# A change to a kernel

A Trainium2 kernel in raw Bass. Each change is traced through the code before it is run; then its result is given, and at the end why.

## The inputs

From the reference program:

~~~python
kernel_name = 'mk_vit_tower_d1_tok_img1024_r4_2f1231'
~~~

The reference program's inputs, by name, type and shape:

~~~text
x: float32 [16, 3, 96, 96]
L0_tok_W: float32 [256, 768]
L0_tok_b: float32 [256]
L0_tok_cls_token: float32 [1, 1, 256]
L0_tok_pos_embedding: float32 [1, 37, 256]
L0_attn_Wq: float32 [256, 1024]
L0_attn_Wk: float32 [256, 512]
L0_attn_Wv: float32 [256, 512]
L0_attn_Wo: float32 [1024, 256]
L0_ffn_shared_up: float32 [2, 128, 256]
L0_ffn_shared_down: float32 [2, 256, 128]
L0_ffn_routed_up: float32 [16, 128, 256]
L0_ffn_routed_down: float32 [16, 256, 128]
L0_ffn_router_w: float32 [16, 256]
~~~

## The kernel

This version passes the check below. Parts that the changes do not touch are left out, as marked.

~~~python
from contextlib import ExitStack
import concourse.bass as bass
from concourse import mybir
F32 = mybir.dt.float32
F32R = mybir.dt.float32r
BF16 = mybir.dt.bfloat16
ALU = mybir.AluOpType
ACT = mybir.ActivationFunctionType
AX_X = mybir.AxisListType.X
P = 128
IMAGES, PATCHES, TOKENS = 16, 36, 37
HALVES = 2
HT = IMAGES // HALVES * TOKENS
T = IMAGES * TOKENS
GROUPS = (3, 3, 2)
NG = HALVES * len(GROUPS)
GN = [g * TOKENS for g in GROUPS] * HALVES
G0 = [sum(GN[:g]) for g in range(NG)]
GMAX = max(GN)
TILES = -(-T // P)
TN = [min(P, T - i * P) for i in range(TILES)]
HID = 256
KH = HID // P
KP = 3 * 16 * 16 // P
D = 128
NH, NKV = 8, 4
ROPED = NH + NKV
QUAD = 4
# ... lines 29 to 35 stand in the diff
PADS = 4
MASKED = -1.0e30
EPS = 1e-5
QKV = (NH + 2 * NKV) * D
CHUNK = 512
SCALE = float(D) ** -0.5
def build(nc, xT, wpT, aux_w, aux_sel, w_qkv, w_o, w_ffn, w_r, cos_t, sin_t, ident_in, mask_in, gate_rows, out):
    outer = ExitStack()
    with outer:
        def sb(name, shape, dt=F32, scope=outer):
            return scope.enter_context(nc.sbuf_tensor(name, shape, dt))
        def sem(name):
            return outer.enter_context(nc.semaphore(name))
        aux_sb = sb("aux_sb", [P, HID])
        aux_parts = sb("aux_parts", [P, HID], F32R)
        aux_high = sb("aux_high", [P, HID], F32R)
        auxs_sb = sb("auxs_sb", [P, TOKENS])
        aux_pick = sb("aux_pick", [P, T], F32R)
        ident = sb("ident", [P, P])
        zeros = sb("zeros", [P, CHUNK], BF16)
# ... lines 56 to 60 left out
        wo_hi = sb("wo_hi", [P, NH, HID], F32R)
        wo_lo = sb("wo_lo", [P, NH, HID], F32R)
        wr_sb = sb("wr_sb", [P, KH, NROUTED])
        h = sb("h", [P, TILES, HID])
        hn = sb("hn", [P, 2, HID])
        hnT = sb("hnT", [P, KH, T])
        hnT_hi = sb("hnT_hi", [P, KH, T], F32R)
        hnT_lo = sb("hnT_lo", [P, KH, T], F32R)
        v_sb = sb("v_sb", [P, NG, NKV * D])
        stats = sb("stats", [P, 2 * TILES, 6])
        mv = sb("mv", [P, 2 * TILES, 2])
# ... lines 72 to 78 stand in the diff
        ssum = sb("ssum", [GMAX, NG, NH])
        sinv = sb("sinv", [GMAX, NG, NH])
        rmax = sb("rmax", [P, TILES])
        rsum = sb("rsum", [P, TILES])
        rinv = sb("rinv", [P, TILES])
        rlog = sb("rlog", [P, TILES, NROUTED])
# ... lines 85 to 88 left out
        gateT = sb("gateT", [NROUTED, T])
        early = ExitStack()
        x_sb = sb("x_sb", [P, KP, T], F32, early)
        wp_sb = sb("wp_sb", [P, KP, HID], F32, early)
        early.close()
        spread = ExitStack()
        gates = sb("gates", [P, NROUTED, T], F32, spread)
        spread.close()
        late = ExitStack()
        heads_hi = sb("heads_hi", [P, NH, T], F32R, late)
        heads_lo = sb("heads_lo", [P, NH, T], F32R, late)
        att = ExitStack()
# ... lines 101 to 112 stand in the diff
        wo_sb = sb("wo_sb", [P, NH, HID], F32, unsplit)
        unsplit.close()
        probs = sb("probs", [GMAX, 2, NH, GMAX], F32, att)
        probsT = sb("probsT", [GMAX, 2, NH, GMAX], F32, att)
        att.close()
        ffn = ExitStack()
# ... lines 119 to 124 left out
        yT = sb("yT", [P, KH, T], F32, ffn)
        ffn.close()
        late.close()
        bank = [outer.enter_context(nc.psum_tensor(f"bank{n}", [P, CHUNK], F32)) for n in range(8)]
        l_x = [sem(f"l_x{k}") for k in range(3)]
        l_later_x = [sem(f"l_later_x{n}") for n in range(3)]
        l_wp = [sem(f"l_wp{k}") for k in range(3)]
        l_aux = sem("l_aux")
        l_const = sem("l_const")
        l_qkv = [sem(f"l_qkv{c}") for c in range(QKV // CHUNK)]
        l_rope = sem("l_rope")
        l_wo = sem("l_wo")
# ... lines 137 to 141 left out
        c_pick = sem("c_pick")
        c_aux_high = sem("c_aux_high")
        c_aux = sem("c_aux")
        c_made = sem("c_made")
        qkv_hi_made = sem("qkv_hi_made")
        qkv_lo_made = sem("qkv_lo_made")
# ... lines 148 to 157 stand in the diff
        mv_made = sem("mv_made")
# ... lines 159 to 165 stand in the diff
        hnT_turned = sem("hnT_turned")
        hnT_kept = sem("hnT_kept")
        hi_made = sem("hi_made")
        lo_made = sem("lo_made")
        qk_made = sem("qk_made")
        qk_swapped = sem("qk_swapped")
# ... lines 172 to 174 left out
        v_made = sem("v_made")
# ... lines 176 to 214 left out
        y1_kept = sem("y1_kept")
        y_turned = sem("y_turned")
        out_made = sem("out_made")
        EXPERT_LOADS = [(a, a + 3) for a in range(0, NEXP, 3)]
        CHUNK_LOADS = [(0, 1), (1, 3), (3, KP)]
        GATE_LOADS = [(0, 1), (1, 2), (2, 4), (4, 10), (10, NROUTED)]
# ... lines 221 to 228 stand in the diff
            return 4 + n % 4 if n < ROPED else 4 + n % 2
        def rope_before(n):
            if n < ROPED:
                return n - 4 if n >= 4 else None
            return max(m for m in range(n) if rope_bank(m) == rope_bank(n))
        def tile(i):
            return slice(i * P, i * P + TN[i])
        def group(g):
            return slice(G0[g], G0[g] + GN[g])
        def half(b):
            return slice(b * HT, (b + 1) * HT)
        def tiles_with(t):
            return -(-t // P)
        def groups_with(t):
            return sum(G0[g] < t for g in range(NG))
        def quad(buf, g, c):
            return buf[0:GN[g], g % 2, QUAD * c:QUAD * c + QUAD, 0:GN[g]]
        def quad_bank(n, g, rows=None):
            return bank[n][0:rows or GN[g], 0:QUAD * GN[g]].rearrange("p (h t) -> p h t", h=QUAD)
        def per_head(buf, g, c):
            return buf[0:GN[g], g, QUAD * c:QUAD * c + QUAD].unsqueeze(2).broadcast_to([GN[g], QUAD, GN[g]])
        UNITS = [(e, b) for b in range(HALVES) for e in range(NSHARED)]
        UNITS += [(e, b) for e in range(NSHARED, NEXP) for b in range(HALVES)]
        NU = len(UNITS)
        def up_bank(u):
            return u % 2 if u < NSHARED * HALVES else u % 4
        def gated_before(u):
            return max(0, u - NSHARED * HALVES)
        def units_until(e):
            return max(u for u, (x, _) in enumerate(UNITS) if x == e) + 1
        def turned_bank(n):
            return bank[(2 if n < TILES else 4) + n % TILES % 2]
        def y_bank(b, m):
            return bank[(6, 4)[b] + m]
        block = outer.enter_context(nc.Block())
        @block.sync
        def _(sp):
            def load_projection(c):
                cs = slice(c * CHUNK, (c + 1) * CHUNK)
                sp.dma_start(wqkv_sb[:, :, cs], w_qkv[:, c, :, :]).then_inc(l_qkv[c], 16)
            for k, (c, d) in enumerate(CHUNK_LOADS):
                sp.dma_start(wp_sb[:, c:d, :], wpT[:, c:d, :]).then_inc(l_wp[k], 16)
            sp.dma_start(auxs_sb[:], aux_sel).then_inc(l_aux, 16)
            for n, (a, z) in enumerate(((P, 2 * P), (2 * P, 3 * P), (3 * P, T))):
                sp.dma_start(x_sb[:, :, a:z], xT[:, :, a:z]).then_inc(l_later_x[n], 16)
            sp.dma_start(ident[:], ident_in).then_inc(l_const, 16)
            load_projection(QKV_ORDER[0])
            sp.dma_start(mask_f[:], mask_in).then_inc(l_const, 16)
            load_projection(QKV_ORDER[1])
            sp.dma_start(cos_sb[:], cos_t).then_inc(l_rope, 16)
            sp.dma_start(sin_sb[:], sin_t).then_inc(l_rope, 16)
            for c in QKV_ORDER[2:]:
                load_projection(c)
            sp.dma_start(wo_sb[:], w_o).then_inc(l_wo, 16)
            sp.dma_start(wr_sb[:], w_r).then_inc(l_wr, 16)
            sp.wait_ge(qk_made, HALVES * ROPED)
            sp.wait_ge(v_made, NG)
# ... lines 286 to 290 left out
            for n, (a, z) in enumerate(GATE_LOADS):
                sp.dma_start(gates[:, a:z, :], gate_rows[a:z, :].unsqueeze(0).broadcast_to([P, z - a, T])).then_inc(l_gates[n], 16)
            for a, z in OUT_STORES:
                sp.wait_ge(out_made, z)
                rows = TN[z - 1]
                sp.dma_start(out[a * P:(z - 1) * P + rows, :].rearrange("(i p) c -> p i c", p=rows),
                             h[0:rows, a:z, :]).then_inc(s_out, 16)
# ... lines 298 to 317 stand in the diff
                pool.wait_ge(qk_swapped, n + 1)
                nc.gpsimd.tensor_tensor(swapped[:, n % 3, :], swapped[:, n % 3, :], sin_sb[:],
                                        ALU.mult).then_inc(qk_sin, 1)
            def normalise(g, c):
                pool.wait_ge(sc_exp, 2 * g + c + 1)
                pool.wait_ge(sc_inv, 2 * g + c + 1)
                nc.gpsimd.tensor_tensor(quad(probs, g, c), quad(probs, g, c), per_head(sinv, g, c),
                                        ALU.mult).then_inc(sc_norm, 1)
            def low_parts(e):
                pool.wait_ge(l_ffn[e // 3], 16)
                pool.wait_ge(exp_hi_made, e + 1)
                if e == 2:
                    pool.wait_ge(sc_made, 2 * NG)
# ... lines 331 to 343 stand in the diff
            normalise(0, 1)
            normalise(1, 0)
            for n in range(17, 20):
                sine(n)
            normalise(1, 1)
            sine(20)
            normalise(2, 0)
            sine(21)
            normalise(2, 1)
            sine(22)
            sine(23)
# ... lines 355 to 365 left out
        def _(act_e):
            for k, (c, d) in enumerate(CHUNK_LOADS):
                act_e.dma_start(x_sb[:, c:d, 0:P], xT[:, c:d, 0:P]).then_inc(l_x[k], 16)
            act_e.dma_start(aux_sb[:], aux_w).then_inc(l_aux, 16)
            def qkv_high(n):
                c = QKV_ORDER[n]
# ... lines 372 to 397 stand in the diff
                    act_e.wait_ge(qk_roped, n - 2)
                ps = bank[rope_bank(n)]
                nc.scalar.activation(swapped[0:64, n % 3, :], ps[64:128, 0:HT], ACT.Copy)
                nc.scalar.activation(swapped[64:128, n % 3, :], ps[0:64, 0:HT], ACT.Copy).then_inc(qk_swapped, 1)
            def keep_v(g):
                act_e.wait_ge(v_made, g + 1)
                nc.scalar.activation(v_sb[0:GN[g], g, :], bank[g % 2][0:GN[g], :], ACT.Copy).then_inc(v_kept, 1)
            def exps(g, c):
                act_e.wait_ge(sc_less, 2 * g + c + 1)
                nc.scalar.activation(quad(probs, g, c), quad(probs, g, c), ACT.Exp, scale=SCALE).then_inc(sc_exp, 1)
            def keep_pT(g, c):
                act_e.wait_ge(pT_turned, 2 * g + c + 1)
                if g >= 2:
                    act_e.wait_ge(pv_made, 2 * (g - 2) + c + 1)
                nc.scalar.activation(quad(probsT, g, c), quad_bank(6 + c, g), ACT.Copy).then_inc(pT_kept, 1)
            def heads_high(g, c):
                act_e.wait_ge(pv_made, 2 * g + c + 1)
                nc.scalar.activation(heads_hi[:, QUAD * c:QUAD * c + QUAD, group(g)], quad_bank(c, g, P),
                                     ACT.Copy).then_inc(pv_hi_kept, 1)
            def gelu(u):
                act_e.wait_ge(up_made, u + 1)
                if u >= ACT_RING:
                    act_e.wait_ge(act_lo_made, u - ACT_RING + 1)
                nc.scalar.activation(act[:, u % ACT_RING, :], bank[up_bank(u)][:, 0:HT], ACT.Gelu).then_inc(act_made, 1)
            def act_high(u):
                r = u % ACT_RING
                if u < NSHARED * HALVES:
                    act_e.wait_ge(act_made, u + 1)
                else:
                    act_e.wait_ge(act_gated, gated_before(u) + 1)
                if u >= ACT_RING:
                    act_e.wait_ge(y_made, u - ACT_RING + 1)
                nc.scalar.activation(act_hi[:, r, :], act[:, r, :], ACT.Copy).then_inc(act_hi_made, 1)
            def router_exp():
# ... lines 432 to 465 stand in the diff
            exps(0, 0)
            for n in range(11, 14):
                swap(n)
            keep_v(3)
            swap(14)
            exps(0, 1)
            keep_v(4)
            swap(15)
            swap(16)
            exps(1, 0)
            swap(17)
            keep_v(5)
            swap(18)
            exps(1, 1)
            swap(19)
            exps(2, 0)
            keep_pT(0, 0)
            swap(20)
# ... lines 484 to 487 left out
            swap(21)
            heads_high(0, 1)
            swap(22)
            keep_pT(1, 1)
            heads_high(1, 0)
            swap(23)
# ... lines 494 to 501 left out
            keep_pT(3, 1)
            heads_high(2, 1)
            exps(4, 1)
            heads_high(3, 0)
            inv_std(5)
            keep_pT(4, 0)
# ... lines 508 to 513 stand in the diff
            inv_std(6)
# ... lines 515 to 529 stand in the diff
            router_exp()
            act_high(1)
            gelu(2)
            act_high(2)
            gelu(3)
            gelu(4)
# ... lines 536 to 550 left out
            for u in range(12, NU):
                gelu(u)
                act_high(u - 1)
            act_high(NU - 1)
            for b in range(HALVES):
                act_e.wait_ge(y_made, NU - 1 + b)
# ... lines 557 to 614 stand in the diff
            def rope_add(n):
                b, head = rope_unit(n)
                dve.wait_ge(qk_cos, n + 1)
                dve.wait_ge(qk_sin, n + 1)
                nc.vector.tensor_tensor(qk[:, head, half(b)], qk[:, head, half(b)], swapped[:, n % 3, :],
                                        ALU.add).then_inc(qk_roped, 1)
# ... lines 621 to 626 left out
            def less_max(g, c):
                if g == 0 and c == 0:
                    dve.wait_ge(wo_lo_made, 1)
# ... lines 630 to 635 left out
                nc.vector.tensor_tensor(quad(probs, g, c), quad_bank(2 + c, g), per_head(smax, g, c),
                                        ALU.subtract).then_inc(sc_less, 1)
            def inv_sum(g, c):
                dve.wait_ge(sc_exp, 2 * g + c + 1)
                nc.vector.tensor_reduce(ssum[0:GN[g], g, QUAD * c:QUAD * c + QUAD], quad(probs, g, c),
                                        AX_X, ALU.add).then_inc(sc_sum, 1)
# ... lines 642 to 644 left out
            def heads_low(g, c):
                dve.wait_ge(pv_hi_kept, 2 * g + c + 1)
                hs = slice(QUAD * c, QUAD * c + QUAD)
                nc.vector.tensor_tensor(heads_lo[:, hs, group(g)], quad_bank(c, g, P),
                                        heads_hi[:, hs, group(g)].bitcast(F32), ALU.subtract).then_inc(pv_lo_kept, 1)
            def add_residual(i):
                dve.wait_ge(wo_made, i + 1)
                r = slice(0, TN[i])
                nc.vector.tensor_tensor(h[r, i, :], turned_bank(TILES + i)[r, 0:HID], h[r, i, :],
                                        ALU.add).then_inc(h_added, 1)
# ... lines 655 to 660 left out
            def router_less_max():
                logits = bank[2][0:P, 0:TILES * NROUTED].rearrange("p (i r) -> p i r", i=TILES)
# ... lines 663 to 666 left out
                nc.vector.tensor_tensor(rlog[:], logits, rmax[:].unsqueeze(2).broadcast_to(per_expert),
                                        ALU.subtract).then_inc(r_less, 1)
            def top_gates():
# ... lines 670 to 673 left out
                nc.vector.tensor_reduce(rsum[:], rexp[:, :, 0:NROUTED], AX_X, ALU.add).then_inc(r_sum, 1)
# ... lines 675 to 682 left out
                nc.vector.tensor_tensor(rlog[:], rexp[:, :, 0:NROUTED], rrest[:, :, 0:NROUTED],
                                        ALU.subtract).then_inc(r_kept, 1)
                dve.wait_ge(r_kept, 1)
                dve.wait_ge(r_inv, 1)
                nc.vector.tensor_tensor(gate[:], rlog[:], rinv[:].unsqueeze(2).broadcast_to(per_expert),
                                        ALU.mult).then_inc(r_gate, 1)
            def keep_gates():
                for n, (a, z) in enumerate(((0, CHUNK), (CHUNK, T))):
                    dve.wait_ge(g_turned, TILES)
                    nc.vector.tensor_copy(gateT[:, a:z], bank[3 - n][0:NROUTED, 0:z - a]).then_inc(g_kept, 1)
            def gated(u):
# ... lines 694 to 697 left out
                nc.vector.tensor_tensor(act[:, u % ACT_RING, :], act[:, u % ACT_RING, :],
                                        gates[:, e - NSHARED, half(b)], ALU.mult).then_inc(act_gated, 1)
            def act_low(u):
                r = u % ACT_RING
                dve.wait_ge(act_hi_made, u + 1)
                nc.vector.tensor_tensor(act_lo[:, r, :], act[:, r, :], act_hi[:, r, :].bitcast(F32),
                                        ALU.subtract).then_inc(act_lo_made, 1)
            def make_zeros():
                nc.vector.memset(zeros[:], 0.0).then_inc(zeros_made, 1)
            def split_added():
                dve.wait_ge(l_aux, 32)
                nc.vector.tensor_copy(aux_high[64:128, :], aux_sb[64:128, :]).then_inc(c_aux_high, 1)
                nc.vector.tensor_copy(aux_pick[:].rearrange("p (i t) -> p i t", t=TOKENS),
                                      auxs_sb[:].unsqueeze(1).broadcast_to([P, IMAGES, TOKENS])).then_inc(c_pick, 1)
                nc.vector.tensor_copy(aux_parts[0:64, :], aux_sb[0:64, :]).then_inc(c_aux, 1)
                dve.wait_ge(c_aux_high, 1)
                nc.vector.tensor_tensor(aux_parts[64:128, :], aux_sb[64:128, :], aux_high[64:128, :].bitcast(F32),
                                        ALU.subtract).then_inc(c_aux, 1)
            def constants(n):
                if n == 0:
                    dve.wait_ge(l_const, 32)
# ... lines 719 to 751 stand in the diff
            cosine(3)
            rope_add(2)
            cosine(4)
            rope_add(3)
# ... lines 756 to 768 stand in the diff
            less_max(0, 0)
            rope_add(8)
            rope_add(9)
            inv_sum(0, 0)
            cosine(11)
# ... lines 774 to 829 left out
            norm_apply(5)
            heads_low(3, 1)
            add_residual(1)
            less_max(5, 1)
            norm_stats(6)
            inv_sum(5, 1)
            zero_logits()
            norm_apply(6)
            heads_low(4, 0)
            heads_low(4, 1)
# ... lines 840 to 860 stand in the diff
            high_parts(3)
            act_low(1)
            act_low(2)
            keep_gates()
            act_low(3)
# ... lines 866 to 883 left out
            for u in range(12, NU):
                gated(u)
                act_low(u - 1)
                if u % HALVES == 1 and u // HALVES + 2 < NEXP:
                    high_parts(u // HALVES + 2)
            act_low(NU - 1)
            for b in range(HALVES):
                dve.wait_ge(y_made, NU - 1 + b)
                nc.vector.tensor_copy(yT[:, 1, half(b)], y_bank(b, 1)[:, 0:HT]).then_inc(y1_kept, 1)
            for i in range(TILES):
                dve.wait_ge(y_turned, i + 1)
                r = slice(0, TN[i])
                nc.vector.tensor_tensor(h[r, i, :], bank[i % 4][r, 0:HID], h[r, i, :],
                                        ALU.add).then_inc(out_made, 1)
        @block.tensor
        def _(pe):
            def three(ps, pairs, more=False):
                for n, (a_hi, a_lo, b_hi, b_lo) in enumerate(pairs):
                    for m, (a, b) in enumerate(((a_hi, b_hi), (a_hi, b_lo), (a_lo, b_hi))):
                        last = nc.tensor.matmul(ps, a, b, start=(n == 0 and m == 0),
                                                stop=(n == len(pairs) - 1 and m == 2 and not more))
                return last
            def warm_up():
                pe.wait_ge(zeros_made, 1)
# ... lines 908 to 923 stand in the diff
                            pe.wait_ge(l_wp[n], 16)
                            pe.wait_ge(l_x[n], 16)
                    nc.tensor.matmul(ps, x_sb[:, k, tile(i)], wp_sb[:, k, :], start=(k == 0), stop=False)
            def tokens_added(i):
# ... lines 928 to 934 stand in the diff
                if n == 0:
# ... lines 936 to 942 stand in the diff
                last.then_inc(hnT_turned, 1)
            def project(n):
                b, head = rope_unit(n)
                if n % ROPED == 0:
                    pe.wait_ge(lo_made, tiles_with((b + 1) * HT))
                if n < ROPED:
                    pe.wait_ge(qkv_lo_made, QKV_ORDER.index(head * D // CHUNK) + 1)
# ... lines 950 to 955 stand in the diff
                       for k in range(KH)]).then_inc(qk_made, 1)
            def values(g):
                pe.wait_ge(lo_made, tiles_with(G0[g] + GN[g]))
                if g == 0:
                    pe.wait_ge(qkv_lo_made, 4)
                if g >= 2:
                    pe.wait_ge(v_kept, g - 1)
                else:
                    pe.wait_ge(h_kept, TILES)
                vs = slice(ROPED * D, QKV)
                three(bank[g % 2][0:GN[g], :],
                      [(hnT_hi[:, k, group(g)], hnT_lo[:, k, group(g)], wqkv_hi[:, k, vs], wqkv_lo[:, k, vs])
                       for k in range(KH)]).then_inc(v_made, 1)
            def scores(g, c):
# ... lines 970 to 976 stand in the diff
                                 mask_b[0:GN[g], :, 0:GN[g]], start=True, stop=False, skip_group_check=True)
                for j in range(QUAD):
                    hd = QUAD * c + j
                    last = nc.tensor.matmul(bank[2 + c][0:GN[g], j * GN[g]:(j + 1) * GN[g]],
                                            qk[:, hd, group(g)], qk[:, NH + hd * NKV // NH, group(g)],
                                            start=False, stop=(j == QUAD - 1), skip_group_check=True)
                last.then_inc(sc_made, 1)
            def turn_probs(g, c):
# ... lines 985 to 987 left out
                else:
                    pe.wait_ge(qk_cos, ROPED)
                for j in range(QUAD):
                    last = nc.tensor.transpose(bank[6 + c][0:GN[g], j * GN[g]:(j + 1) * GN[g]],
# ... lines 992 to 994 left out
            def attend(g, c):
# ... lines 996 to 998 left out
                else:
                    pe.wait_ge(v_kept, NG)
                for j in range(2):
                    kv = 2 * c + j
                    last = nc.tensor.matmul(
                        bank[c][:, 2 * j * GN[g]:2 * (j + 1) * GN[g]].rearrange("p (h t) -> p h t", h=2),
                        v_sb[0:GN[g], g, kv * D:(kv + 1) * D],
                        probsT[0:GN[g], g % 2, 2 * kv:2 * kv + 2, 0:GN[g]], start=True, stop=True)
                last.then_inc(pv_made, 1)
            def project_out(i):
                pe.wait_ge(pv_lo_kept, 2 * groups_with(i * P + TN[i]))
                if i == 0:
# ... lines 1011 to 1017 stand in the diff
            def route(i):
# ... lines 1019 to 1025 stand in the diff
                last.then_inc(rl_made, 1)
            def turn_gates():
                pe.wait_ge(r_gate, 1)
                for i in range(TILES):
                    turned, at = (bank[3], i * P) if i * P < CHUNK else (bank[2], 0)
                    nc.tensor.transpose(turned[0:NROUTED, at:at + TN[i]], gate[0:TN[i], i, :],
                                        ident[0:TN[i], 0:TN[i]]).then_inc(g_turned, 1)
            def up(u):
# ... lines 1034 to 1036 left out
                pe.wait_ge(lo_made, TILES + tiles_with((b + 1) * HT))
                if u < 2:
                    pe.wait_ge(pv_lo_kept, 2 * NG)
                elif up_bank(u) < 2 or u >= 8:
# ... lines 1041 to 1043 left out
                three(bank[up_bank(u)][:, 0:HT],
                      [(exp_hi[:, s, k * P:(k + 1) * P], exp_lo[:, s, k * P:(k + 1) * P],
                        hnT_hi[:, k, half(b)], hnT_lo[:, k, half(b)]) for k in range(KH)]).then_inc(up_made, 1)
            def down(u):
                e, b = UNITS[u]
                s, r = e % SPLIT_RING, u % ACT_RING
                if e == 0:
# ... lines 1051 to 1057 stand in the diff
                    for n, (w, a) in enumerate(((exp_hi, act_hi), (exp_hi, act_lo), (exp_lo, act_hi))):
                        last = nc.tensor.matmul(y_bank(b, m)[:, 0:HT], w[:, s, ws], a[:, r, :],
                                                start=(e == 0 and n == 0), stop=(e == NEXP - 1 and n == 2))
                last.then_inc(y_made, 1)
            def turn_back(i):
                pe.wait_ge(y0_kept, 1 + (i * P + TN[i] > HT))
                pe.wait_ge(y1_kept, 1 + (i * P + TN[i] > HT))
# ... lines 1065 to 1068 left out
                for m in range(KH):
                    last = nc.tensor.transpose(bank[i % 4][0:TN[i], m * P:(m + 1) * P], yT[:, m, tile(i)], ident[:])
                last.then_inc(y_turned, 1)
            warm_up()
            tokens(0)
            tokens_added(0)
            tokens(1)
# ... lines 1076 to 1101 stand in the diff
            values(3)
            for n in range(11, 14):
                project(n)
            values(4)
            scores(0, 1)
            project(14)
            scores(1, 0)
            project(15)
            project(16)
            values(5)
            project(17)
# ... lines 1113 to 1115 left out
            project(18)
            project(19)
            turn_probs(0, 1)
            scores(2, 1)
            project(20)
            attend(0, 0)
            turn_probs(1, 0)
            project(21)
            turn_probs(1, 1)
            attend(0, 1)
            project(22)
            attend(1, 0)
            project(23)
# ... lines 1129 to 1148 left out
            turn_norm(5)
# ... lines 1150 to 1153 left out
            turn_norm(6)
# ... lines 1155 to 1157 left out
            turn_norm(7)
# ... lines 1159 to 1161 left out
            turn_norm(8)
# ... lines 1163 to 1165 left out
            turn_norm(9)
# ... lines 1167 to 1187 left out
def kernel(x, L0_tok_W, L0_tok_b, L0_tok_cls_token, L0_tok_pos_embedding, L0_attn_Wq, L0_attn_Wk, L0_attn_Wv,
# ... lines 1189 to 1195 left out
    px = px.reshape(KP, P, IMAGES, PATCHES)
    xT = np.zeros((KP, P, IMAGES, TOKENS), px.dtype)
    xT[:, :, :, 1:] = px
    xT = xT.reshape(KP, P, T).transpose(1, 0, 2)
    wpT = np.asarray(L0_tok_W).reshape(HID, KP, P).transpose(2, 1, 0)
    added = np.concatenate([np.asarray(L0_tok_pos_embedding)[0], np.asarray(L0_tok_b)[None],
                            np.asarray(L0_tok_cls_token)[0]])
    one = np.zeros((TOKENS + 2, TOKENS), np.float32)
    one[:TOKENS] = np.eye(TOKENS)
    one[TOKENS, 1:] = 1
    one[TOKENS + 1, 0] = 1
    aux_w = np.zeros((2, P // 2, HID), added.dtype)
    aux_w[:, :TOKENS + 2] = added
    aux_w = aux_w.reshape(P, HID)
    aux_sel = np.zeros((2, P // 2, TOKENS), np.float32)
    aux_sel[:, :TOKENS + 2] = one
    aux_sel = aux_sel.reshape(P, TOKENS)
    w_qkv = np.concatenate([np.asarray(L0_attn_Wq), np.asarray(L0_attn_Wk), np.asarray(L0_attn_Wv)], axis=1)
    w_qkv = w_qkv.reshape(KH, P, QKV // CHUNK, CHUNK).transpose(1, 2, 0, 3)
    w_o = np.asarray(L0_attn_Wo).reshape(NH, P, HID).transpose(1, 0, 2)
    ups = np.concatenate([np.asarray(L0_ffn_shared_up), np.asarray(L0_ffn_routed_up)])
    downs = np.concatenate([np.asarray(L0_ffn_shared_down), np.asarray(L0_ffn_routed_down)])
    ups = ups.reshape(NEXP, P, KH, P).transpose(3, 0, 2, 1).reshape(P, NEXP, KH * P)
    w_ffn = np.concatenate([ups, downs.transpose(2, 0, 1)], axis=2)
    w_r = np.asarray(L0_ffn_router_w).reshape(NROUTED, KH, P).transpose(2, 1, 0)
    inv_freq = (1.0 / 10000.0 ** (np.arange(0, D, 2, dtype=np.float32) / np.float32(D))).astype(np.float32)
    freqs = np.outer(np.arange(TOKENS, dtype=np.float32), inv_freq)
    emb = np.concatenate([freqs, freqs], axis=1).T
    sign = np.where(np.arange(D) < D // 2, -1.0, 1.0)[:, None]
    cos_t = np.tile(np.cos(emb), (1, IMAGES // HALVES))
    sin_t = np.tile(np.sin(emb) * sign, (1, IMAGES // HALVES))
# ... lines 1227 to 1238 left out
    gate_rows = nc.dram_tensor("gate_rows", (NROUTED, T), F32, kind="Internal").ap()
    out = nc.dram_tensor("out", (T, HID), F32, kind="ExternalOutput").ap()
    build(nc, *args, gate_rows, out)
    got = run_bass_kernel_spmd(nc, [arrays], core_ids=[0]).results[0]["out"]
    return got.reshape(IMAGES, TOKENS, HID)
~~~

## The check

Each version is built for the chip and then run in the instruction-level simulator with its race detector on. The run must end, and the outputs must be finite and agree with the reference within bounds. A version can fail by a data race, a semaphore race, a deadlock, NaN or inf, wrong values, a read of memory that it has not written, or a refusal by the build. The simulator fills memory that was never written with NaN and refuses most reads of bytes that still belong to an earlier tile. The race detector takes semaphore waits and drains, with what follows from them, as order. Queue order serves between TensorE's matmuls and transposes, except in the row-tile case below; on another engine it does not order a compute instruction's write after an earlier compute instruction's read, whatever the distance. It also counts as data races, when nothing orders them, two engines on one PSUM bank and 32-partition quadrant, reads included; two matmuls from different row tiles of one tiling mode into one bank and quadrant; and two Pool instructions in which different Q7 cores both read or both write the same 16 partitions, the cores being counted from each operand's start partition. A wait on an engine's compute instruction covers its earlier compute instructions. Most reads of SBUF or PSUM bytes last written under another tensor's name are refused, padding included.

## Change 1, to the kernel above

~~~diff
--- before.py
+++ after.py
@@ -29,7 +29,6 @@
 NSHARED, NROUTED, TOPK = 2, 16, 4
 NEXP = NSHARED + NROUTED
 EXPW = KH * P + HID
-SPLIT_FROM = 2
 SPLIT_RING = 4
 WARM_UPS = 7
 ACT_RING = 4
@@ -72,7 +71,6 @@
         vare = sb("vare", [P, 2 * TILES])
         lnv = sb("lnv", [P, 2 * TILES])
         y0 = sb("y0", [P, 2 * TILES])
-        y0y0 = sb("y0y0", [P, 2 * TILES])
         vyy = sb("vyy", [P, 2 * TILES])
         rstd = sb("rstd", [P, 2 * TILES])
         smax = sb("smax", [GMAX, NG, NH])
@@ -101,12 +99,6 @@
         wqkv_sb = sb("wqkv_sb", [P, KH, QKV], F32, att)
         wqkv_hi = sb("wqkv_hi", [P, KH, QKV], F32R, att)
         wqkv_lo = sb("wqkv_lo", [P, KH, QKV], F32R, att)
-        parts = ExitStack()
-        wp_hi = sb("wp_hi", [P, KP, HID], F32R, parts)
-        wp_lo = sb("wp_lo", [P, KP, HID], F32R, parts)
-        x_hi = sb("x_hi", [P, KP, T - SPLIT_FROM * P], F32R, parts)
-        x_lo = sb("x_lo", [P, KP, T - SPLIT_FROM * P], F32R, parts)
-        parts.close()
         qk = sb("qk", [P, ROPED, T], F32, att)
         swapped = sb("swapped", [P, 3, HT], F32, att)
         unsplit = ExitStack()
@@ -148,10 +140,6 @@
         wo_hi_made = sem("wo_hi_made")
         wo_lo_made = sem("wo_lo_made")
         zeros_made = sem("zeros_made")
-        wp_hi_made = sem("wp_hi_made")
-        wp_lo_made = sem("wp_lo_made")
-        x_hi_made = sem("x_hi_made")
-        x_lo_made = sem("x_lo_made")
         tok_made = sem("tok_made")
         h_kept = sem("h_kept")
         stats_made = sem("stats_made")
@@ -159,7 +147,6 @@
         vare_made = sem("vare_made")
         ln_made = sem("ln_made")
         y0_made = sem("y0_made")
-        yy_made = sem("yy_made")
         vyy_made = sem("vyy_made")
         rstd_made = sem("rstd_made")
         hn_made = sem("hn_made")
@@ -221,8 +208,8 @@
         OUT_STORES = [(0, 2), (2, 4), (4, TILES)]
         QKV_ORDER = (0, 2, 1, 3)
         ROPE_ORDER = [0, 8, 1, 2, 9, 3, 4, 10, 5, 6, 11, 7]
-        def split_tile(i):
-            return slice((i - SPLIT_FROM) * P, (i - SPLIT_FROM) * P + TN[i])
+        def token_bank(i):
+            return bank[(0, 1, 6, 7, 0)[i]]
         def rope_unit(n):
             return n // ROPED, ROPE_ORDER[n % ROPED]
         def rope_bank(n):
@@ -298,20 +285,6 @@
             sp.wait_ge(s_out, 16 * len(OUT_STORES))
         @block.gpsimd
         def _(pool):
-            def wp_low():
-                pool.wait_ge(wp_hi_made, 1)
-                nc.gpsimd.tensor_tensor(wp_lo[:], wp_sb[:], wp_hi[:].bitcast(F32), ALU.subtract).then_inc(wp_lo_made, 1)
-            def qkv_low(n):
-                c = QKV_ORDER[n]
-                cs = slice(c * CHUNK, (c + 1) * CHUNK)
-                pool.wait_ge(l_qkv[c], 16)
-                pool.wait_ge(qkv_hi_made, n + 1)
-                nc.gpsimd.tensor_tensor(wqkv_lo[:, :, cs], wqkv_sb[:, :, cs], wqkv_hi[:, :, cs].bitcast(F32),
-                                        ALU.subtract).then_inc(qkv_lo_made, 1)
-            def wo_low():
-                pool.wait_ge(l_wo, 16)
-                pool.wait_ge(wo_hi_made, 1)
-                nc.gpsimd.tensor_tensor(wo_lo[:], wo_sb[:], wo_hi[:].bitcast(F32), ALU.subtract).then_inc(wo_lo_made, 1)
             def sine(n):
                 if n == 0:
                     pool.wait_ge(l_rope, 32)
@@ -331,13 +304,7 @@
                 nc.gpsimd.tensor_tensor(exp_lo[:, e % SPLIT_RING, :], ffn_sb[:, e, :],
                                         exp_hi[:, e % SPLIT_RING, :].bitcast(F32),
                                         ALU.subtract).then_inc(exp_lo_made, 1)
-            wp_low()
-            for n in range(0, 4):
-                qkv_low(n)
-            for n in range(0, 8):
-                sine(n)
-            wo_low()
-            for n in range(8, 16):
+            for n in range(0, 16):
                 sine(n)
             normalise(0, 0)
             sine(16)
@@ -372,26 +339,31 @@
                 cs = slice(c * CHUNK, (c + 1) * CHUNK)
                 act_e.wait_ge(l_qkv[c], 16)
                 nc.scalar.activation(wqkv_hi[:, :, cs], wqkv_sb[:, :, cs], ACT.Copy).then_inc(qkv_hi_made, 1)
-            def patches_high(i):
-                if i < TILES - 1:
-                    act_e.wait_ge(l_later_x[i - 1], 16)
-                nc.scalar.activation(x_hi[:, :, split_tile(i)], x_sb[:, :, tile(i)], ACT.Copy).then_inc(x_hi_made, 1)
             def keep_tokens(i):
-                act_e.wait_ge(tok_made, i + 1)
-                nc.scalar.activation(h[0:TN[i], i, :], bank[i % 2][0:TN[i], 0:HID], ACT.Copy).then_inc(h_kept, 1)
+                act_e.wait_ge(hn_made, i + 1)
+                nc.scalar.activation(h[0:TN[i], i, :], token_bank(i)[0:TN[i], 0:HID], ACT.Copy).then_inc(h_kept, 1)
             def inv_std(n):
                 r = slice(0, TN[n % TILES])
                 act_e.wait_ge(vare_made, n + 1)
-                nc.scalar.activation(lnv[r, n:n + 1], vare[r, n:n + 1], ACT.Ln).then_inc(ln_made, 1)
+                nc.scalar.activation(lnv[r, n:n + 1], vare[r, n:n + 1], ACT.Ln, scale=-2.0).then_inc(ln_made, 1)
                 act_e.wait_ge(ln_made, n + 1)
                 nc.scalar.activation(y0[r, n:n + 1], lnv[r, n:n + 1], ACT.Exp, scale=-0.5).then_inc(y0_made, 1)
-            def keep_turned(n):
+            def turned_high(n):
                 i = n % TILES
                 act_e.wait_ge(hnT_turned, n + 1)
                 if n >= TILES:
-                    act_e.wait_ge(lo_made, i + 1)
+                    act_e.wait_ge(qk_made, HALVES * ROPED)
+                    act_e.wait_ge(v_made, NG)
+                src = turned_bank(n)[:, 0:KH * TN[i]].rearrange("p (k t) -> p k t", k=KH)
+                nc.scalar.activation(hnT_hi[:, :, tile(i)], src, ACT.Copy).then_inc(hi_made, 1)
+            def keep_turned(n):
+                i = n % TILES
+                act_e.wait_ge(lo_made, n + 1)
                 src = turned_bank(n)[:, 0:KH * TN[i]].rearrange("p (k t) -> p k t", k=KH)
                 nc.scalar.activation(hnT[:, :, tile(i)], src, ACT.Copy).then_inc(hnT_kept, 1)
+            def wo_high():
+                act_e.wait_ge(l_wo, 16)
+                nc.scalar.activation(wo_hi[:], wo_sb[:], ACT.Copy).then_inc(wo_hi_made, 1)
             def swap(n):
                 act_e.wait_ge(qk_made, n + 1)
                 if n >= 3:
@@ -432,34 +404,33 @@
                 act_e.wait_ge(r_less, 1)
                 nc.scalar.activation(rexp[:, :, 0:NROUTED], rlog[:], ACT.Exp).then_inc(r_exp, 1)
             act_e.preload_act_table_set("natural_log_exp_and_others")
+            inv_std(0)
             keep_tokens(0)
-            patches_high(2)
-            inv_std(0)
-            patches_high(3)
+            qkv_high(0)
+            inv_std(1)
+            turned_high(0)
             keep_tokens(1)
-            patches_high(4)
-            qkv_high(0)
-            keep_tokens(2)
-            inv_std(1)
             qkv_high(1)
             inv_std(2)
-            keep_turned(0)
+            turned_high(1)
+            keep_tokens(2)
+            turned_high(2)
+            qkv_high(2)
+            inv_std(3)
             keep_tokens(3)
-            keep_turned(1)
-            qkv_high(2)
-            keep_turned(2)
+            turned_high(3)
             qkv_high(3)
-            inv_std(3)
+            inv_std(4)
             keep_tokens(4)
             swap(0)
-            swap(1)
-            inv_std(4)
-            keep_turned(3)
-            for n in range(2, 8):
+            turned_high(4)
+            for n in range(1, 4):
+                swap(n)
+            wo_high()
+            for n in range(4, 8):
                 swap(n)
             keep_v(0)
             keep_v(1)
-            keep_turned(4)
             keep_v(2)
             for n in range(8, 11):
                 swap(n)
@@ -508,6 +479,7 @@
             exps(5, 0)
             heads_high(3, 1)
             keep_pT(4, 1)
+            turned_high(5)
             keep_turned(5)
             heads_high(4, 0)
             exps(5, 1)
@@ -515,15 +487,19 @@
             keep_pT(5, 0)
             heads_high(4, 1)
             keep_pT(5, 1)
+            turned_high(6)
             keep_turned(6)
             heads_high(5, 0)
             heads_high(5, 1)
             inv_std(7)
+            turned_high(7)
             keep_turned(7)
             inv_std(8)
+            turned_high(8)
             keep_turned(8)
             inv_std(9)
             gelu(0)
+            turned_high(9)
             keep_turned(9)
             act_high(0)
             gelu(1)
@@ -557,58 +533,53 @@
                 nc.scalar.activation(yT[:, 0, half(b)], y_bank(b, 0)[:, 0:HT], ACT.Copy).then_inc(y0_kept, 1)
         @block.vector
         def _(dve):
-            def wp_high():
-                for n in range(len(CHUNK_LOADS)):
-                    dve.wait_ge(l_wp[n], 16)
-                nc.vector.tensor_copy(wp_hi[:], wp_sb[:]).then_inc(wp_hi_made, 1)
-            def patches_low(i):
-                dve.wait_ge(x_hi_made, i - SPLIT_FROM + 1)
-                nc.vector.tensor_tensor(x_lo[:, :, split_tile(i)], x_sb[:, :, tile(i)],
-                                        x_hi[:, :, split_tile(i)].bitcast(F32), ALU.subtract).then_inc(x_lo_made, 1)
+            def qkv_low(n):
+                c = QKV_ORDER[n]
+                cs = slice(c * CHUNK, (c + 1) * CHUNK)
+                dve.wait_ge(qkv_hi_made, n + 1)
+                nc.vector.tensor_tensor(wqkv_lo[:, :, cs], wqkv_sb[:, :, cs], wqkv_hi[:, :, cs].bitcast(F32),
+                                        ALU.subtract).then_inc(qkv_lo_made, 1)
+            def normed(n):
+                i = n % TILES
+                return token_bank(i)[0:TN[i], 0:HID] if n < TILES else h[0:TN[i], i, :]
             def norm_stats(n):
                 i = n % TILES
                 r = slice(0, TN[i])
                 if n < TILES:
-                    dve.wait_ge(h_kept, n + 1)
+                    dve.wait_ge(tok_made, n + 1)
                 else:
                     dve.wait_ge(h_added, i + 1)
-                nc.vector.bn_stats(stats[r, n, :], h[r, i, :]).then_inc(stats_made, 1)
+                nc.vector.bn_stats(stats[r, n, :], normed(n)).then_inc(stats_made, 1)
                 dve.wait_ge(stats_made, n + 1)
                 nc.vector.bn_aggr(mv[r, n, :], stats[r, n, :]).then_inc(mv_made, 1)
                 dve.wait_ge(mv_made, n + 1)
-                nc.vector.tensor_scalar(vare[r, n:n + 1], mv[r, n, 1:2], EPS, None, ALU.add).then_inc(vare_made, 1)
+                nc.vector.tensor_scalar(vare[r, n:n + 1], mv[r, n, 1:2], EPS, -0.5, ALU.add,
+                                        ALU.mult).then_inc(vare_made, 1)
             def norm_apply(n):
                 i = n % TILES
                 r = slice(0, TN[i])
+                one = slice(n, n + 1)
                 dve.wait_ge(y0_made, n + 1)
-                nc.vector.tensor_tensor(y0y0[r, n:n + 1], y0[r, n:n + 1], y0[r, n:n + 1],
-                                        ALU.mult).then_inc(yy_made, 1)
-                dve.wait_ge(yy_made, n + 1)
-                nc.vector.tensor_scalar(vyy[r, n:n + 1], y0y0[r, n:n + 1], vare[r, n:n + 1], -0.5,
+                nc.vector.tensor_scalar(vyy[r, one], y0[r, one], y0[r, one], vare[r, one],
                                         ALU.mult, ALU.mult).then_inc(vyy_made, 1)
                 dve.wait_ge(vyy_made, n + 1)
-                nc.vector.scalar_tensor_tensor(out=rstd[r, n:n + 1], in0=vyy[r, n:n + 1], scalar=1.5,
-                                               in1=y0[r, n:n + 1], op0=ALU.add, op1=ALU.mult).then_inc(rstd_made, 1)
+                nc.vector.tensor_scalar(rstd[r, one], vyy[r, one], 1.5, y0[r, one],
+                                        ALU.add, ALU.mult).then_inc(rstd_made, 1)
                 dve.wait_ge(rstd_made, n + 1)
                 if n >= 2:
                     dve.wait_ge(hnT_turned, n - 1)
-                nc.vector.tensor_scalar(hn[r, n % 2, :], h[r, i, :], mv[r, n, 0:1], rstd[r, n:n + 1],
+                nc.vector.tensor_scalar(hn[r, n % 2, :], normed(n), mv[r, n, 0:1], rstd[r, one],
                                         ALU.subtract, ALU.mult).then_inc(hn_made, 1)
-            def split(n):
+            def turned_low(n):
                 i = n % TILES
-                dve.wait_ge(hnT_kept, n + 1)
-                if n >= TILES:
-                    dve.wait_ge(qk_made, HALVES * ROPED)
-                    dve.wait_ge(v_made, NG)
-                nc.vector.tensor_copy(hnT_hi[:, :, tile(i)], hnT[:, :, tile(i)]).then_inc(hi_made, 1)
                 dve.wait_ge(hi_made, n + 1)
-                nc.vector.tensor_tensor(hnT_lo[:, :, tile(i)], hnT[:, :, tile(i)],
-                                        hnT_hi[:, :, tile(i)].bitcast(F32), ALU.subtract).then_inc(lo_made, 1)
+                src = turned_bank(n)[:, 0:KH * TN[i]].rearrange("p (k t) -> p k t", k=KH)
+                nc.vector.tensor_tensor(hnT_lo[:, :, tile(i)], src, hnT_hi[:, :, tile(i)].bitcast(F32),
+                                        ALU.subtract).then_inc(lo_made, 1)
             def cosine(n):
                 b, head = rope_unit(n)
                 if n == 0:
                     dve.wait_ge(l_rope, 32)
-                    dve.wait_ge(tok_made, TILES)
                 dve.wait_ge(qk_swapped, n + 1)
                 nc.vector.tensor_tensor(qk[:, head, half(b)], bank[rope_bank(n)][:, 0:HT], cos_sb[:],
                                         ALU.mult).then_inc(qk_cos, 1)
@@ -719,33 +690,36 @@
                     nc.vector.tensor_copy(ident_b[:], ident[:]).then_inc(c_made, 1)
                 else:
                     nc.vector.tensor_copy(mask_b[:], mask_f[:].unsqueeze(1).broadcast_to([GMAX, QUAD, GMAX])).then_inc(c_made, 1)
-            def wo_high():
-                dve.wait_ge(l_wo, 16)
-                nc.vector.tensor_copy(wo_hi[:], wo_sb[:]).then_inc(wo_hi_made, 1)
+            def wo_low():
+                dve.wait_ge(wo_hi_made, 1)
+                nc.vector.tensor_tensor(wo_lo[:], wo_sb[:], wo_hi[:].bitcast(F32), ALU.subtract).then_inc(wo_lo_made, 1)
             def zero_logits():
                 dve.wait_ge(sc_less, 2 * NG)
                 nc.vector.memset(bank[2][0:P, 0:TILES * NROUTED], 0.0).then_inc(rl_zeroed, 1)
             make_zeros()
-            wp_high()
             split_added()
             norm_stats(0)
-            patches_low(2)
             norm_apply(0)
-            patches_low(3)
+            constants(0)
             norm_stats(1)
-            patches_low(4)
+            norm_apply(1)
+            qkv_low(0)
             norm_stats(2)
-            norm_apply(1)
+            turned_low(0)
             norm_apply(2)
-            for n in range(0, 3):
-                split(n)
+            qkv_low(1)
             norm_stats(3)
+            turned_low(1)
+            turned_low(2)
             norm_apply(3)
+            qkv_low(2)
             norm_stats(4)
+            norm_apply(4)
+            turned_low(3)
             cosine(0)
+            qkv_low(3)
+            turned_low(4)
             cosine(1)
-            wo_high()
-            constants(0)
             rope_add(0)
             cosine(2)
             rope_add(1)
@@ -756,13 +730,11 @@
             rope_add(4)
             cosine(5)
             rope_add(5)
-            norm_apply(4)
+            wo_low()
             cosine(6)
             rope_add(6)
             cosine(7)
             constants(1)
-            split(3)
-            split(4)
             rope_add(7)
             for n in range(8, 11):
                 cosine(n)
@@ -840,21 +812,21 @@
             add_residual(2)
             high_parts(1)
             norm_stats(7)
-            split(5)
+            turned_low(5)
             norm_apply(7)
             heads_low(5, 0)
             heads_low(5, 1)
             add_residual(3)
-            split(6)
+            turned_low(6)
             norm_stats(8)
-            split(7)
+            turned_low(7)
             norm_apply(8)
             add_residual(4)
             norm_stats(9)
             high_parts(2)
             norm_apply(9)
-            split(8)
-            split(9)
+            turned_low(8)
+            turned_low(9)
             router_less_max()
             act_low(0)
             top_gates()
@@ -908,16 +880,11 @@
                 for _ in range(WARM_UPS):
                     nc.tensor.matmul(bank[7][:], zeros[:, 0:P], zeros[:], start=True, stop=True)
             def tokens(i):
-                ps = bank[i % 2][0:TN[i], 0:HID]
-                if i >= SPLIT_FROM:
-                    pe.wait_ge(wp_lo_made, 1)
-                    pe.wait_ge(x_lo_made, i - SPLIT_FROM + 1)
-                    pe.wait_ge(h_kept, i - 1)
-                    three(ps, [(x_hi[:, k, split_tile(i)], x_lo[:, k, split_tile(i)], wp_hi[:, k, :], wp_lo[:, k, :])
-                               for k in range(KP)], more=True)
-                    return
-                if i == 1:
-                    pe.wait_ge(l_later_x[0], 16)
+                ps = token_bank(i)[0:TN[i], 0:HID]
+                if 0 < i < TILES - 1:
+                    pe.wait_ge(l_later_x[i - 1], 16)
+                if i == TILES - 1:
+                    pe.wait_ge(h_kept, 1)
                 for k in range(KP):
                     for n, (first, _) in enumerate(CHUNK_LOADS):
                         if k == first and i == 0:
@@ -928,7 +895,7 @@
                 if i == 0:
                     pe.wait_ge(c_pick, 1)
                     pe.wait_ge(c_aux, 2)
-                nc.tensor.matmul(bank[i % 2][0:TN[i], 0:HID], aux_pick[:, tile(i)], aux_parts[:], start=False,
+                nc.tensor.matmul(token_bank(i)[0:TN[i], 0:HID], aux_pick[:, tile(i)], aux_parts[:], start=False,
                                  stop=True).then_inc(tok_made, 1)
             def turn_norm(n):
                 i = n % TILES
@@ -936,7 +903,7 @@
                     pe.wait_ge(l_const, 32)
                 pe.wait_ge(hn_made, n + 1)
                 if 2 <= n < TILES:
-                    pe.wait_ge(hnT_kept, n - 1)
+                    pe.wait_ge(lo_made, n - 1)
                 for k in range(KH):
                     last = nc.tensor.transpose(turned_bank(n)[:, k * TN[i]:(k + 1) * TN[i]],
                                                hn[0:TN[i], n % 2, k * P:(k + 1) * P], ident[0:TN[i], 0:TN[i]])
@@ -950,6 +917,8 @@
                 before = rope_before(n)
                 if before is not None:
                     pe.wait_ge(qk_cos, before + 1)
+                elif n >= 2:
+                    pe.wait_ge(h_kept, n + 1)
                 cs = slice(head * D, (head + 1) * D)
                 three(bank[rope_bank(n)][:, 0:HT],
                       [(wqkv_hi[:, k, cs], wqkv_lo[:, k, cs], hnT_hi[:, k, half(b)], hnT_lo[:, k, half(b)])
@@ -970,7 +939,7 @@
                 pe.wait_ge(qk_roped, ROPED * (g // len(GROUPS)) + (c + 1) * ROPED // 2)
                 if g == 0:
                     pe.wait_ge(c_made, 2)
-                    pe.wait_ge(hnT_kept, TILES)
+                    pe.wait_ge(lo_made, TILES)
                 if g:
                     pe.wait_ge(sc_less, 2 * (g - 1) + c + 1)
                 nc.tensor.matmul(quad_bank(2 + c, g), ident_b[0:GN[g], 0:GN[g]],
@@ -1011,7 +980,7 @@
                     pe.wait_ge(wo_lo_made, 1)
                     pe.wait_ge(qk_cos, HALVES * ROPED)
                 if i >= 2:
-                    pe.wait_ge(hnT_kept, TILES + i - 1)
+                    pe.wait_ge(hnT_kept, i - 1)
                 three(turned_bank(TILES + i)[0:TN[i], 0:HID],
                       [(heads_hi[:, k, tile(i)], heads_lo[:, k, tile(i)], wo_hi[:, k, :], wo_lo[:, k, :])
                        for k in range(NH)]).then_inc(wo_made, 1)
@@ -1019,7 +988,7 @@
                 if i == 0:
                     pe.wait_ge(l_wr, 16)
                     pe.wait_ge(rl_zeroed, 1)
-                pe.wait_ge(hnT_kept, TILES + i + 1)
+                pe.wait_ge(hnT_kept, i + 1)
                 for k in range(KH):
                     last = nc.tensor.matmul(bank[2][0:TN[i], i * NROUTED:(i + 1) * NROUTED], hnT[:, k, tile(i)],
                                             wr_sb[:, k, :], start=(k == 0), stop=(k == KH - 1))
@@ -1051,7 +1020,7 @@
                     if b == 0:
                         pe.wait_ge(pT_kept, 2 * NG)
                     else:
-                        pe.wait_ge(hnT_kept, 2 * TILES)
+                        pe.wait_ge(hnT_kept, TILES)
                 pe.wait_ge(act_lo_made, u + 1)
                 for m in range(KH):
                     ws = slice(KH * P + m * P, KH * P + (m + 1) * P)
@@ -1076,26 +1045,26 @@
             tokens_added(1)
             tokens(2)
             tokens_added(2)
+            turn_norm(0)
             tokens(3)
-            turn_norm(0)
             tokens_added(3)
             turn_norm(1)
             turn_norm(2)
             tokens(4)
+            tokens_added(4)
             project(0)
-            tokens_added(4)
-            for n in range(1, 4):
+            turn_norm(3)
+            project(1)
+            project(2)
+            turn_norm(4)
+            for n in range(3, 6):
                 project(n)
-            turn_norm(3)
-            project(4)
-            project(5)
             values(0)
             project(6)
             project(7)
             values(1)
             project(8)
             values(2)
-            turn_norm(4)
             project(9)
             project(10)
             scores(0, 0)
~~~

### Trace

1. Hunks in order.
- Constants, buffers: `SPLIT_FROM`, `y0y0`, `wp_hi/lo`, `x_hi/lo` go.
- Semaphores: `wp_*_made`, `x_*_made`, `yy_made` go.
- `token_bank(i)` gives banks 0, 1, 6, 7, 0 and replaces `split_tile`.
- Pool: `wp_low`, `qkv_low`, `wo_low` go; only sine and the later work remain.
- ACT: `keep_tokens` waits on `hn_made`; Ln gets scale -2.0; `turned_high` is new; `keep_turned` waits on `lo_made`; `wo_high` moves in; the call order changes, and `keep_turned(0..4)` are gone.
- DVE: `qkv_low`, `normed`, `turned_low`, `wo_low` are new; the norm arithmetic changes; `cosine` loses the `tok_made` wait; `split` calls become `turned_low`.
- PE: plain `tokens`; waits move from `hnT_kept` to `lo_made`; `project` gains an `h_kept` wait; the `hnT_kept` counts in `project_out`, `route`, `down` drop by TILES; the opening call order changes.

2. Norm arithmetic. `vare` = (var+EPS)·(-0.5). `ACT.Ln, scale=-2.0` gives ln(var+EPS), and `y0` = exp(-0.5·ln). `vyy` = y0·y0·vare = -0.5·v·y0². `rstd` = (vyy+1.5)·y0. This is the same Newton step. The pointer scalars y0 and vare are both fp32, and the Trainium skill's Vector engine page demands the same dtype of two [P, 1] scalars in one instruction. The values hold.

3. Token banks. Can tokens(4) overwrite bank 0 early? It waits `h_kept, 1`; keep_tokens(0) waits `hn_made, 1`, which follows norm_stats(0) and norm_apply(0). project(2) writes bank 6 and waits `h_kept, 3`; project(3) writes bank 7 and waits 4. The warm-ups in bank 7 precede tokens(3) on TensorE. values(0) and values(1), in banks 0 and 1, wait `h_kept, TILES`. DVE and ACT reads of one token bank are separated by `hn_made`. Closed.

4. Turned banks 2 and 3. turn_norm(2) waits `lo_made, 1`, and turned_low(0) itself waits `hi_made, 1`, so both readers are done. turn_norm(4) waits `lo_made, 3`, likewise. scores(0, c) waits `lo_made, TILES`, which covers both readers of both banks.

5. Does the opening finish?
- ACT inv_std(0) meets norm_stats(0); keep_tokens(0) meets norm_apply(0); qkv_high(0) needs only the load.
- DVE turned_low(0) needs turned_high(0), which needs turn_norm(0), placed on PE after tokens_added(2).
- norm_apply(2) needs inv_std(2), which follows keep_tokens(1) and qkv_high(1). Both are reachable.
- turned_high(2) needs turn_norm(2), hence `hn_made` 3 and `lo_made` 1; both come.
- project(0) needs `lo_made` tiles_with(296)=3 and `qkv_lo_made` 1. turned_low(2) precedes norm_apply(3), which does not wait on project(0).
- turn_norm(3) needs `hn_made` 4 and `lo_made` 2. Then turned_high(3), inv_std(4), norm_apply(4) and turn_norm(4) follow.
- cosine(0) needs swap(0), which comes after keep_tokens(4) (`hn_made` 5), and norm_apply(4) precedes cosine(0) on DVE.
- project(3) needs `h_kept` 4, and keep_tokens(3) is before turned_high(3).
- project(6), head 4, chunk 1, needs `qkv_lo_made` 3; qkv_low(2) is early.

No cycle appears here.

6. `wo_sb` and `probs` share space. wo_high is on ACT after swap(3), and wo_low on DVE after rope_add(5), waiting `wo_hi_made`. less_max(0,0) waits `wo_lo_made, 1` before `probs` is written, which covers both readers. The removed `parts` lay under `qk`; with it gone the dropped `tok_made` wait guards nothing.

7. The second norm, n = 5 to 9. turned_high(5) waits `qk_made` 24 and `v_made` 6, so old readers of `hnT_hi/lo` are finished; turned_low(5) follows through `hi_made`. Then keep_turned(5) has:
`act_e.wait_ge(lo_made, n + 1)`, that is `lo_made` >= 6.
Calls turned_low(0..4) give 5. The name is new, so every call is in the diff; the sixth is turned_low(5).

8. What waits for keep_turned(5)? `hnT_kept` starts at 0, and its first increment is keep_turned(5), since calls 0 to 4 were deleted. project_out(2) holds `pe.wait_ge(hnT_kept, i - 1)`, that is 1. So project_out(2) needs keep_turned(5), which needs turned_low(5).

9. Where does turned_low(5) stand on DVE? The hunk shows `add_residual(2)`, `high_parts(1)`, `norm_stats(7)`, `turned_low(5)`. add_residual(2) begins with `dve.wait_ge(wo_made, i + 1)`, that is `wo_made` >= 3. Only project_out increments `wo_made`. Tiles 0 and 1 bring it to 2; any third distinct tile has i >= 2 and waits `hnT_kept` >= 1 at least. So the circle is: DVE at add_residual(2) waits for PE project_out(2); PE waits for ACT keep_turned(5); ACT waits for DVE turned_low(5), which stands behind add_residual(2).

10. Could this circle have existed before? The old keep_turned(5) waited only for `hnT_turned` 6 and `lo_made` 1; `split(5)` came after it and was not needed for it. The old order therefore ran, and the new `lo_made, n + 1` wait closes the circle. PE call lines around project_out(2) are left out, but no placement there supplies the missing increment.

11. Remaining places. route(i) waits `hnT_kept, i + 1` and down waits TILES; these match five increments. Bank 4 at project_out(2) would be safe after keep_turned(5), since that follows both other readers. The numbers are right and only the order fails. ACT reading PSUM and writing F32R SBUF is legal, and so is DVE `bn_stats` on a PSUM source.

12. Weighing. No earlier race, unwritten read or refusal was found in the printed lines. The circle of steps 7 to 9 rests on printed waits and per-engine order, and holds on every schedule. The forecast is a deadlock in the output projection, with DVE held at add_residual(2).

Verdict before the run: it deadlocks (chance of passing: 3 in 100).

### Result

The version deadlocked.

~~~text
DeadlockException: Deadlock detected!
simulate(): machine quiescent with 50 timeline(s) still parked — deadlock:
  core 0 I-1099: parked on SemWait { wait: SyncWait { sync_type: semaphore, id: 164, ant_name: Some("sc_exp"), wait_mode: sem_ge_imm, wait_value: Some(12), wait_reg: None }, receive_overhead_ns: 7 }
  core 0 I-177: parked on SemWait { wait: SyncWait { sync_type: semaphore, id: 164, ant_name: Some("sc_exp"), wait_mode: sem_ge_imm, wait_value: Some(12), wait_reg: None }, receive_overhead_ns: 8 }
  core 0 I-1963: parked on SemWait { wait: SyncWait { sync_type: semaphore, id: 151, ant_name: Some("hnT_kept"), wait_mode: sem_ge_imm, wait_value: Some(1), wait_reg: None }, receive_overhead_ns: 29 }
[cut]
~~~

## Trying a fix

Two entries wait for `sc_exp` 12, the counts of inv_sum(5, 1) and normalise(5, 1); the third waits for `hnT_kept` 1, as project_out(2) does. On ACT `exps(5, 1)` stands behind `keep_turned(5)`, whose new wait asks `lo_made` 6 from turned_low(5). DVE has inv_sum(5, 1) before that call, so it stops earlier than the add_residual(2) of step 9. Further circles wait: turned_low(6) is behind add_residual(3), and turned_low(8) is behind norm_apply(9), which needs inv_std(9) behind keep_turned(8). The repair must free keep_turned from DVE without both engines reading one bank. In the second norm turned_low can subtract from `hnT` after `hnT_kept`; moving single calls would need several moves around left-out lines.

~~~diff
--- before.py
+++ after.py
@@ -359,5 +359,5 @@
             def keep_turned(n):
                 i = n % TILES
-                act_e.wait_ge(lo_made, n + 1)
+                act_e.wait_ge(hnT_turned, n + 1)
                 src = turned_bank(n)[:, 0:KH * TN[i]].rearrange("p (k t) -> p k t", k=KH)
                 nc.scalar.activation(hnT[:, :, tile(i)], src, ACT.Copy).then_inc(hnT_kept, 1)
@@ -575,4 +575,7 @@
                 dve.wait_ge(hi_made, n + 1)
                 src = turned_bank(n)[:, 0:KH * TN[i]].rearrange("p (k t) -> p k t", k=KH)
+                if n >= TILES:
+                    dve.wait_ge(hnT_kept, i + 1)
+                    src = hnT[:, :, tile(i)]
                 nc.vector.tensor_tensor(hnT_lo[:, :, tile(i)], src, hnT_hi[:, :, tile(i)].bitcast(F32),
                                         ALU.subtract).then_inc(lo_made, 1)
~~~

keep_turned(5) to keep_turned(9) now follow turned_high on ACT with no wait on DVE, so all the circles open. DVE no longer reads those turned banks, and `hnT_kept` covers both ACT reads before project_out reuses a bank. The counts 1 to 5 fit `i + 1`, and no space is added. The first norm is unchanged. The remaining risk is a race or wrong value later in the kernel that the deadlock hid, or a left-out line. Chance of passing: 85 in 100.

The patched version passed the check.

The run confirms that nothing else fails the check; neither edit was tested alone, and no chip ran it. It is a cure: `turned_low` waits for the copy-out in the second norm, giving up the change's direct PSUM read there. "must free keep_turned from DVE" is false, since by the printed order moving the DVE calls `turned_low(5)`, `turned_low(6)` and `turned_low(8)` ahead of what blocks them would also open the circles (not run), and those ACT and DVE calls are printed, not "around left-out lines". "DVE no longer reads those turned banks" holds for `turned_low`; `add_residual` still reads them.

## Why change 1 failed

The rule comes from the code: each engine's calls wait in its order, so a wait may not ask for an increment whose call stands behind something that needs the waiting engine to move on. Before the change `split` read `hnT` in SBUF, after the copy-out. The turned data in the bank then had one reader, and `keep_turned(n)` did not wait for `split(n)` of the same n; in the second norm it waited only for the first norm's split of that tile. A chip would hang too (not run); the Trainium skill's page on debugging hangs names unsatisfiable semaphore waits as a cause.

The trace in hindsight. Steps 7 and 8 hold, and with step 9 they decide the verdict. The circle in step 9 exists in the code, but it is not the one met first.

Step 12 is false in "with DVE held at add_residual(2)": DVE stops earlier, at `inv_sum(5, 1)`, by the printed call order and the parked waits for `sc_exp` 12. The trace never listed that circle of ACT and DVE, since step 8 looked only at who waits for `hnT_kept`. It also missed the later ones, at n = 6 and n = 8.

Step 10 did not need the PE lines left out. The patched version passes with the opening order of step 5, the arithmetic of step 2 and the banks of steps 3 and 4 unchanged. The trace named no second fault.

To carry over. When a call is made to wait for another engine's step, list everything queued behind that wait on its engine and everything queued ahead of the awaited step on the other, and look for a call in the second list that waits for one in the first, before following longer circles through a third engine.
